# Transformer block with self-attention, cross-attention and a routed mixture of experts

A Trainium2 kernel in raw Bass, and a series of changes to it. Each change is traced through the code, then its result is given.

Four batches of 256 tokens pass through self-attention and cross-attention, each followed by a layer norm, and the rows are then scattered by chosen expert into `sorted_x` in DRAM. Every engine walks the same `ORDER` list of steps, and SP and Pool issue the DMAs. Matmuls fill the PSUM buffers `SA`, `MA`, `SB` and `MB`, which the Scalar and Vector engines empty; named semaphores in `s`, counted per batch or per use, order all of it by hand. The last phase runs 15 tiles of 128 sorted rows, one for each of 8 experts and 7 more whose expert is read at run time, through a gated feed-forward with ping-pong banks `UP[par]`. That phase reuses SBUF of the attention phase as rooms for weights and intermediates.

## The inputs

The reference program's inputs, by name, type and shape:

~~~text
x: float32 [4, 256, 128]
ctx_1024: float32 [4, 256, 128]
L0_attn_qkv_w: float32 [384, 128]
L0_attn_temperature: float32 [16, 1, 1]
L0_attn_proj_w: float32 [128, 128]
L0_attn_proj_b: float32 [128]
L0_xattn_Wq: float32 [128, 128]
L0_xattn_bq: float32 [128]
L0_xattn_Wk: float32 [128, 128]
L0_xattn_bk: float32 [128]
L0_xattn_Wv: float32 [128, 128]
L0_xattn_bv: float32 [128]
L0_xattn_Er: float32 [256, 8]
L0_ffn_router_w: float32 [128, 8]
L0_ffn_router_b: float32 [8]
L0_ffn_w1: float32 [8, 128, 1024]
L0_ffn_b1: float32 [8, 1024]
L0_ffn_w2: float32 [8, 512, 128]
L0_ffn_b2: float32 [8, 128]
~~~

## The kernel

This version passes the check below. Parts that the changes do not touch are left out, as marked.

~~~python
from contextlib import ExitStack
import concourse.bass as bass
from concourse import mybir
FP32 = mybir.dt.float32
BF16 = mybir.dt.bfloat16
I32 = mybir.dt.int32
U32 = mybir.dt.uint32
ALU = mybir.AluOpType
ACT = mybir.ActivationFunctionType
AX = mybir.AxisListType
NB, NT, C = 4, 256, 128
H, D = 16, 8
P = 128
TT = NT // P
NTK = NB * TT
HEADS_A_GROUP = 4
NG = H // HEADS_A_GROUP
VW = 32
NTERM = 6
SR = NTERM * D
QB = 32
NQB = NT // QB
E, F = 8, 512
SLOTS = P
NTILE = NB * TT + E - 1
LN_EPS = 1e-5
MASKED = -1e30
ROW = C + 1
REGION = NB * NT
NMORE = NTILE - E
PARKED = NMORE + 1
STAGES = 4
OUTS = 4
BLANK_PIECES, BLANK_ROWS = 4, 9
WARMING = 18
def steps_of(text):
    return tuple((stage, step, int(batch)) for stage, step, batch in (x.split(".") for x in text.split()))
ORDER = steps_of("""
    A1.qkv.0 A1.qkn.0 A1.qkT.0 A1.qsin.0 A1.k5.0 A1.vcp.0 A1.qkv.1 A1.k4.0 A1.k2.0 A1.d0.0 A1.d1.0 A1.d2.0
    A1.d3.0 A1.d4.0 A1.d5.0 A1.d6.0 A1.d7.0 A1.d8.0 A1.d9.0 A1.d10.0 A2.xpb.0 A1.d11.0 A1.d12.0 A1.d13.0
    A1.d14.0 A2.cx.0 W.v6.0 A1.d15.0 A1.qkn.1 A1.shT.0 A1.qkT.1 W.bl0.0 A1.qsin.1 A2.k2T.0 W.bl1.0 W.u0.0 B.v.0
    A1.k6.0 A2.st0.0 A2.st1.0 A2.st2.0 A2.st3.0 A2.st4.0 A2.st5.0 A2.st6.0 A2.st7.0 A2.pv0.0 A2.pv1.0 A2.st8.0
    A2.st9.0 A2.st10.0 A2.st11.0 A2.nm0.0 A2.st12.0 A1.k1.1 A2.st13.0 A2.st14.0 A2.cx.1 A2.st15.0 A1.k3.1
    A2.pv2.0 A2.pv3.0 A1.d0.1 A1.d1.1 A2.nm1.0 A1.d2.1 W.bl2.0 A1.d3.1 A2.oT.0 A1.d4.1 A2.proj.0 A2.ln1.0
# ... lines 45 to 70 left out
A_FILLS = {"A1.qkv": ("qkv0", "qkv1"), "A1.qkT": ("qkT",), "A2.pv1": ("pv0",), "A2.nm0": ("norm0",), "A2.k2T": ("k2T",),
           "A2.pv3": ("pv1",), "A2.nm1": ("norm1",), "A2.oT": ("oT",), "A2.proj": ("proj",), "A2.x1T": ("x1T",),
           "A2.q2T": ("q2T",), "A1.shT": ("shiftT",)}
B_FILLS = {"B.v": ("v",), **{f"B.tr{q}": (f"tr{q}",) for q in range(NQB)}, "B.pv0": ("pv0",), "B.pv1": ("pv1",),
           "B.nm0": ("norm0",), "B.nm1": ("norm1",), "B.x2T": ("x2T",), "B.lg": ("logits",), "B.rk": ("ranks",)}
def fills(table):
    return [(b, f) for stage, step, b in ORDER for f in table.get(f"{stage}.{step}", ())]
IN_A = {use: n + 1 for n, use in enumerate(fills(A_FILLS))}
IN_B = {use: n + 1 for n, use in enumerate(fills(B_FILLS))}
SCORES = [(name, b, int(step[len(name):])) for stage, step, b in ORDER for name in (step.rstrip("0123456789"),)
          if (stage, name) in (("A1", "d"), ("A2", "st"))]
TURN = {use: n for n, use in enumerate(SCORES)}
def bank_a(name, b, u):
    return TURN[name, b, u] % 2
def pace_points():
    points, last = {}, None
    for stage, step, b in ORDER:
        name, index = step.rstrip("0123456789"), step[len(step.rstrip("0123456789")):]
        if stage == "W":
            points[step] = last
        elif (stage, name) in PACED_BY:
            signal, per_batch, per_step = PACED_BY[stage, name]
            last = (signal, per_batch * b + per_step * (int(index or 0) + 1))
    return points
PACED_BY = {("A1", "qsin"): ("qs_in", 48, 48), ("A1", "d"): ("sa_full", 16, 1), ("A1", "shT"): ("m_in", 16, 16), ("A2", "st"): ("st_full", 16, 1),
            ("A2", "q2T"): ("qz_in", 32, 32), ("B", "sc"): ("sc_full", NQB, 1)}
PACE = pace_points()
def pace_point(step):
    return PACE[step]
def banks_b(qb):
    return (qb,) if qb < NQB // 2 else (2 * (qb % 2), 2 * (qb % 2) + 1)
def a_full(b, use):
    return IN_A[b, use]
def b_full(b, use):
    return IN_B[b, use]
def build(nc, x_rows, x_cols, ctx_cols, wqkv_t, temperature, wproj_t, proj_b, wq_t, bq, wk_t, bk, wv_t, bv,
          er_t, router_w, router_b, w1, b1_cols, w2, b2, out):
    ctx = ExitStack()
    with ctx:
        def one(ap):
            return ap.squeeze(0)
        def sb(name, shape, dt=FP32):
            return ctx.enter_context(nc.sbuf_tensor(name, shape, dt))
        def pb(name, shape, dt=FP32):
            return ctx.enter_context(nc.psum_tensor(name, shape, dt))
        def sem(name):
            return ctx.enter_context(nc.semaphore(name))
        def dram(name, shape, dt=FP32):
            return nc.dram_tensor(name, shape, dt, kind="Internal").ap()
# ... lines 120 to 147 left out
        EW = 400
# ... lines 149 to 190 left out
        Z = sb("Z", [P, H, NT], BF16)
        QZ = sb("QZ", [P, H, NT], BF16)
        KZ = sb("KZ", [P, H, NT], BF16)
# ... lines 194 to 239 left out
        tile_row = sb("tile_row", [P, NMORE], I32)
        QZr = QZ[:, :, :].rearrange("p h t -> p (h t)").bitcast(FP32)
        KZr = KZ[:, :, :].rearrange("p h t -> p (h t)").bitcast(FP32)
        def rooms(tile, spec):
            at, got = 0, []
            for n_, width in spec:
                got.append(tile[:, at:at + n_ * width].rearrange("p (n w) -> p n w", w=width))
                at += n_ * width
            return got
        blank = P2b[:, :, :, :].rearrange("p k h q -> p (k h q)")[:, 0:BLANK_ROWS * ROW].rearrange("p (r c) -> p r c", c=ROW)
        flatP1 = P1[:, :, :, :, :].rearrange("p g k h q -> p (g k h q)")
        flatP2b = P2b[:, :, :, :].rearrange("p k h q -> p (k h q)")
        more_w1 = [half_[:, 0:8, :].rearrange("p h t -> p (h t)").bitcast(FP32) for half_ in (QS0[:, 0:8, :], QS0[:, 8:16, :], KS0)] + [more_room[:, :]]
        more_w2 = [QZ[:, 4 * i:4 * i + 4, :].rearrange("p h t -> p (h t)").bitcast(FP32).rearrange("p (k c) -> p k c", c=C) for i in range(STAGES)]
        xg, = rooms(KZr, ((NTILE, ROW),))
        act_, xgT, y, res3 = rooms(flatP1, ((2, F), (2, P), (OUTS, C), (2, C)))
        sg, = rooms(P2a[:, :, :].rearrange("p h q -> p (h q)"), ((2, F),))
        bias_cols = sb("bias_cols", [P, E, 2 * F // P])
        more_cols = sb("more_cols", [P, NMORE, 2 * F // P])
        b2_row = sb("b2_row", [P, E, C])
        more_b2 = sb("more_b2", [P, STAGES, C])
        xb2 = sb("xb2", [P, 2, C])
        hot = sb("hot", [P, NMORE, E])
        picked = KS2[:, :, :].rearrange("p h t -> p (h t)").bitcast(FP32)[:, 0:NMORE * 2 * F // P * E].rearrange("p (d k e) -> p d k e", k=2 * F // P, e=E)
        st3 = sb("st3", [P, 2, 6])
        mv3 = sb("mv3", [P, 2, 2])
        ve3 = sb("ve3", [P, 2])
        rs3 = sb("rs3", [P, 2])
        token = sb("token", [P, NTILE], I32)
        SA = pb("SA", [P, 2, 512])
        MA = pb("MA", [P, 512])
        SB = pb("SB", [P, 4, 512])
        MB = pb("MB", [P, 512])
        MAb = MA[:, :].bitcast(BF16)
        MBb = MB[:, :].bitcast(BF16)
        UP = ([SA[:, 0, :], SA[:, 1, :]], [SB[:, 0, :], SB[:, 1, :]])
        s = {n: sem(n) for n in (
            "wqkv_in", "w_in", "temp_in", "c_in", "er_in", "fill", "v1_fill", "ident_ok", "consts", "er_split", "er_stacked", "bigw",
            "dchain", "pchain",
            "ma_full", "ma_free", "mb_full", "mb_free",
            "xT_in", "xtok_in", "n2_ok", "n2c_ok", "rn_ok", "qkn_ok", "v1_ok", "xpb_ok", "spa_ok", "pa_out", "qs_in",
            "stack_fill", "sa_full", "negm1_ok", "m_out", "m_in", "st_full", "exp1", "ve1_ok", "rs1_ok", "x1_ok",
            "cT_in", "spk_ok", "spq_ok", "pk_out", "pq_out", "z_fill", "kz_fill", "kz_in", "qz_in", "z_ok", "sc_full", "copied", "maxed", "shifted",
            "exp2", "ve2_ok", "rs2_ok", "x2_ok",
            "oh_ok", "slot_ok", "row_known", "te_ok", "scat", "bias_in", "more_cols_ok", "more_in0", "more_in1", "more_in2", "more_in3", "xb2_ok",
            "xg_in0", "xg_in1", "xg_in2", "xg_in3", "xgT_full", "xgT_ok", "gate_full", "up_full", "sg_ok", "act_ok", "down_full", "res3_ok", "st3_ok", "mv3_ok",
            "ve3_ok", "rs3_ok", "x3_ok", "o_out0", "o_out1", "o_out2", "o_out3",
        )}
        block = ctx.enter_context(nc.Block())
        def scattered(b):
            return 16 * BLANK_PIECES + 16 * TT * b
        def wait(eng, name, value):
            if not (value <= 0):
                eng.wait_ge(s[name], value)
        def turns(steps):
            for stage, step, b in ORDER:
                name, index = step.rstrip("0123456789"), step[len(step.rstrip("0123456789")):]
                if (stage, name) in steps:
                    steps[stage, name](b, *([int(index)] if index else []))
        def tile_steps(*work):
            for turn in range(-1, NTILE + 2):
                for offset, f in work:
                    if 0 <= turn + offset < NTILE:
                        f(turn + offset, (turn + offset) % 2)
        XG_GROUPS = (("xg_in0", 0, 1), ("xg_in1", 1, 3), ("xg_in2", 3, E), ("xg_in3", E, NTILE))
        def group_of(j):
            return next(g_ for g_ in XG_GROUPS if g_[1] <= j < g_[2])
        def wait_rows(eng, j):
            name, first, past = group_of(j)
            wait(eng, name, 16 * (past - first))
        @block.sync
        def _(sp):
            def load(dst, src, name):
                sp.dma_start(dst, src).then_inc(s[name], 16)
# ... lines 314 to 329 left out
            Q_ROWS = (((0, 3, 0),), ((5, 1, 1),), ((3, 2, 1),))
            K_ROWS = (((2, 3, 0),), ((5, 1, 1),), ((0, 2, 1),))
            def write_parts(dst, Sp, which, rows, name):
                for at, n, first in rows:
                    src = Sp[:, 0, which, :].unsqueeze(1).broadcast_to([P, n, NT]) if n == 3 else Sp[:, first:first + n, which, :]
                    load(dst[which, at:at + n].rearrange("w p t -> p w t"), src, name)
            def stack(parts, which):
                return parts[which].rearrange("w (d h) t -> (w d) h t", h=H)
            def half_stack(parts, which, g):
                return parts[which].rearrange("w (d g j) t -> g (w d) j t", g=2, j=H // 2)[g]
            def next_x(b):
                if b + 1 < NB:
                    sp.wait_ge(s["ma_full"], a_full(b, "qkv1"))
                    load(xT[:, :], x_cols[b + 1], "xT_in")
            def q_k_out(b):
                wait(sp, "qs_in", b * 48)
                for part in range(3):
                    sp.wait_ge(s["spa_ok"], 3 * b + part + 1)
                    write_parts(parts_a, SpA, 0, Q_ROWS[part], "pa_out")
                    write_parts(parts_a, SpA, 1, K_ROWS[part], "pa_out")
            def q_k_in(b):
                wait(sp, "st_full", (b - 1) * 16)
                if b == 1:
                    wait(sp, "stack_fill", 1)
# ... lines 354 to 364 left out
            def context(b):
                if b > 0:
                    wait(sp, "mb_full", b_full(b - 1, "v"))
                load(cT[:, :], ctx_cols[b], "cT_in")
            def residual_in(b):
                wait(sp, "xpb_ok", b)
                load(x_tok[:, :, :], x_rows[b], "xtok_in")
            def cross_keys(b):
                wait(sp, "kz_in", b * 32)
                for part in range(3):
                    sp.wait_ge(s["spk_ok"], 3 * b + part + 1)
                    write_parts(parts_b, SpB, 1, K_ROWS[part], "pk_out")
                wait(sp, "sc_full", (b - 1) * NQB)
                if b == 0:
                    wait(sp, "kz_fill", 1)
# ... lines 380 to 382 left out
            def cross_queries(b):
                wait(sp, "qz_in", b * 32)
                for part in range(3):
                    sp.wait_ge(s["spq_ok"], 3 * b + part + 1)
                    write_parts(parts_b, SpB, 0, Q_ROWS[part], "pq_out")
                wait(sp, "sc_full", (b - 1) * NQB)
                if b < 2:
                    sp.wait_ge(s["z_fill"], b + 1)
# ... lines 391 to 399 left out
            })
            sp.wait_ge(s["scat"], scattered(NB))
            for e in range(E):
                load(xg[:, e, :], sorted_x[e * REGION:e * REGION + SLOTS, :], group_of(e)[0])
            sp.wait_ge(s["st_full"], 16 * NB)
            sp.wait_ge(s["sc_full"], NQB * NB)
            sp.wait_ge(s["row_known"], 1)
            sp.wait_ge(s["te_ok"], 1)
            def more_rows(d):
                at = sp.value_load(tile_row[0:1, d:d + 1], min_val=0, max_val=E * REGION + (PARKED - 1) * SLOTS)
                load(xg[:, E + d, :], sorted_x[bass.ds(at, SLOTS), :], group_of(E + d)[0])
            def more_weights(d):
                e = sp.value_load(tile_e[0:1, d:d + 1], min_val=0, max_val=E - 1)
                if d >= STAGES:
                    wait(sp, "down_full", E + d - STAGES + 1)
                    wait(sp, "res3_ok", E + d - STAGES + 1)
                load(more_w1[d % STAGES], one(w1[bass.ds(e, 1)]), f"more_in{d % STAGES}")
                load(more_w2[d % STAGES], one(w2[bass.ds(e, 1)]), f"more_in{d % STAGES}")
                load(more_b2[:, d % STAGES, :], one(b2[bass.ds(e, 1), :]).partition_broadcast(P), f"more_in{d % STAGES}")
            for d in range(NMORE):
                more_rows(d)
            for d in range(NMORE):
                more_weights(d)
            for room in range(OUTS):
                sp.wait_ge(s[f"o_out{room}"], 16 * len(range(room, NTILE, OUTS)))
        @block.gpsimd
        def _(pool):
            n = [0]
            def link(ins):
                ins.then_inc(s["pchain"], 1)
                n[0] += 1
                pool.wait_ge(s["pchain"], n[0])
# ... lines 432 to 440 left out
            store = sorted_x.rearrange("(p k m r) c -> k p m (r c)", p=P, k=BLANK_PIECES, r=BLANK_ROWS)
            def paced(step):
                if pace_point(step):
                    wait(pool, *pace_point(step))
            def blank_store(b, k):
                paced(f"bl{k}")
                pool.dma_start(store[k], blank.rearrange("p r c -> p (r c)").unsqueeze(1).broadcast_to(store[k].shape)).then_inc(s["scat"], 16)
            def up_weights(b, e):
                paced(f"u{e}")
                pool.dma_start(w1_sb[:, e, :], w1[e]).then_inc(s["bigw"], 16)
            def down_weights(b, e):
                paced(f"v{e}")
                if e < 6:
                    pool.wait_ge(s["st_full"], 16 * NB)
                pool.dma_start(w2_sb[:, e, :, :], w2[e]).then_inc(s["bigw"], 16)
            def late_constants(b):
                if b > 0:
# ... lines 458 to 466 left out
            def stack_er(b, k):
                if k == 0:
                    pool.wait_ge(s["er_split"], 1)
                    for half_, at in ((0, 0), (64, 1)):
                        for blk, w in enumerate((1, 2, 0, 0, 0, 1)):
                            pool.dma_start(ErS[half_ + D * blk:half_ + D * blk + D, at:at + NT], er_parts[:, w, :]).then_inc(s["er_stacked"], 16)
                        pool.dma_start(ErS[half_ + SR:half_ + SR + 1, NT + at:NT + at + 140], er_mask[:, NT:NT + 140]).then_inc(s["er_stacked"], 16)
            def root(dst, src, needs, ready, count):
                wait(pool, needs, count)
                g.tensor_tensor(out=dst, in0=src, in1=half[:, 0:src.shape[1]], op=ALU.pow).then_inc(s[ready], 1)
            def add_bias(b):
# ... lines 478 to 481 left out
                g.tensor_tensor(out=xpb[:, :, :], in0=x_tok[:, :, :],
                                in1=pbias[:, :].unsqueeze(1).broadcast_to([P, TT, C]), op=ALU.add).then_inc(s["xpb_ok"], 1)
            def scatter_rows(b):
                pool.wait_ge(s["slot_ok"], b + 1)
                for i in range(TT):
                    pool.indirect_dma_start(out=sorted_x, out_offset=bass.IndirectOffsetOnAxis(ap=slot[:, i:i + 1], axis=0),
                                            in_=x2[:, i, :], in_offset=None).then_inc(s["scat"], 16)
            turns({
                ("A1", "qkT"): late_constants, ("A1", "k"): stack_er,
# ... lines 491 to 495 left out
            })
            def root3(j, par):
                pool.wait_ge(s["ve3_ok"], j + 1)
                g.tensor_tensor(out=rs3[:, par:par + 1], in0=ve3[:, par:par + 1], in1=half[:, 0:1], op=ALU.pow).then_inc(s["rs3_ok"], 1)
# ... lines 500 to 507 left out
        def _(act):
            a = nc.scalar
            def copy(dst, src):
                return a.activation(dst, src, ACT.Copy)
            def a_out(b, use, dst, src):
                wait(act, "ma_full", a_full(b, use))
                copy(dst, src).then_inc(s["ma_free"], 1)
            def b_out(b, use, dst, src):
                wait(act, "mb_full", b_full(b, use))
                copy(dst, src).then_inc(s["mb_free"], 1)
            def qkv_out(b):
                wait(act, "qkn_ok", b)
                wait(act, "v1_ok", b)
                for i in range(TT):
                    a_out(b, f"qkv{i}", qkv[:, i, :], MA[:, 0:3 * C])
                    act.wait_ge(s["ma_free"], a_full(b, f"qkv{i}"))
                    for k in range(2):
                        ins = a.activation(sq[:, 2 * i + k, :], qkv[:, i, k * C:(k + 1) * C], ACT.Square,
                                           accum_out=n2[:, 2 * i + k:2 * i + k + 1])
                ins.then_inc(s["n2_ok"], 1)
            def qkT_out(b):
                wait(act, "spa_ok", 3 * b)
                a_out(b, "qkT", qkT[:, :, :], MA[:, :].rearrange("p (w t) -> p w t", w=2))
            def values(b):
                if b == 0:
                    wait(act, "v1_fill", 1)
                a.activation(V1[:, :, :, 0:D], qkv[:, :, 2 * C:3 * C].rearrange("p t (h d) -> p t h d", d=D), ACT.Copy)\
                    .then_inc(s["v1_ok"], 1)
            def shifts(b):
                wait(act, "m_out", b * 16)
                a_out(b, "shiftT", nmT[:, :], MAb[0:TT * H, 0:P])
            def exp1(b, u):
                hp, kt = divmod(u, 2)
                grp, i = divmod(hp, 2)
                act.wait_ge(s["st_full"], b * 16 + u + 1)
                if u == 8:
                    act.wait_ge(s["ma_full"], a_full(b, "pv0"))
                a.activation(P1[:, grp % 2, kt, 2 * i:2 * i + 2, :].rearrange("p h t -> p (h t)"),
                             SA[:, bank_a("st", b, u), :], ACT.Exp).then_inc(s["exp1"], 1)
            def weighed1(b, grp):
                if grp % 2:
                    a_out(b, f"pv{grp // 2}", OT1[:, :], MA[:, :])
            def rough(qb):
                return Sm if qb in (2, 3) else Sb
            def copy_scores(b, qb):
                act.wait_ge(s["sc_full"], b * NQB + qb + 1)
                if qb in (4, 5):
                    act.wait_ge(s["mb_full"], b_full(b, f"tr{qb - 4}"))
                if qb >= 6:
                    wait(act, "maxed", b * 4 + qb - 5)
                if qb < 2:
                    wait(act, "maxed", b * 4 + qb - 1)
                if qb in (2, 3) and b > 0:
                    wait(act, "mb_full", b_full(b - 1, f"tr{qb + 4}"))
                copy(rough(qb)[:, qb % 2, :], SB[:, banks_b(qb)[0], :]).then_inc(s["copied"], 1)
            def exp2(b, qb):
                act.wait_ge(s["shifted"], b * NQB + qb + 1)
                if b == 0 and qb == 4:
                    act.wait_ge(s["scat"], 16 * BLANK_PIECES)
                qs, at = slice(QB * (qb % 4), QB * (qb % 4) + QB), banks_b(qb)[0]
                if qb < 4:
# ... lines 569 to 582 left out
            a.activation(early[:, :], early[:, :], ACT.Sigmoid)
            def column(j, k):
                return bias_cols[:, j, k:k + 1] if j < E else more_cols[:, j - E, k:k + 1]
            def rows_out(j, par):
                wait(act, "up_full", j - 1)
                act.wait_ge(s["xgT_full"], j + 1)
                copy(xgT[:, par, :], MA[:, 0:P]).then_inc(s["xgT_ok"], 1)
            def gate(j, par):
                if j == 0:
                    wait(act, "bias_in", 32)
                if j == E:
                    wait(act, "more_cols_ok", 1)
                wait(act, "act_ok", j - 1)
                act.wait_ge(s["gate_full"], j + 1)
                for k in range(F // P):
                    q = slice(k * P, (k + 1) * P)
                    a.activation(sg[:, par, q], UP[par][1][:, q], ACT.Sigmoid, bias=column(j, F // P + k))\
                        .then_inc(s["sg_ok"], 1)
            tile_steps((1, rows_out), (0, gate))
        @block.vector
        def _(dve):
            v = nc.vector
            n = [0]
            def link(ins):
                ins.then_inc(s["dchain"], 1)
                n[0] += 1
                dve.wait_ge(s["dchain"], n[0])
            def part_ok(ins, name, number):
                ins.then_inc(s[name], 1)
                wait(dve, name, number)
            def words(tile):
                return tile[:, :, :].rearrange("p h t -> p (h t)").bitcast(U32)
            TWO_ONES = 0x3F803F80
            v.memset(early[:, :], 0.0).then_inc(s["fill"], 1)
            link(v.memset(words(QS0), 0))
            link(v.memset(words(KS0), 0))
            v.memset(words(KS0[96:97, :, :]), TWO_ONES).then_inc(s["fill"], 1)
            dve.wait_ge(s["temp_in"], 16)
            link(v.reciprocal(temp[:, :], temp[:, :]))
            link(v.tensor_scalar(trow[:, :, :], temp[:, :].unsqueeze(1).broadcast_to([P, D, H]), 1.0 / D, None, ALU.mult))
            def value_ones(values_, name):
                link(v.memset(values_[:, :, :, :], 0.0))
                v.memset(values_[:, :, :, D:D + 1], 1.0).then_inc(s[name], 1)
            def split_er():
# ... lines 627 to 632 left out
                v.tensor_tensor(out=er_parts[:, 2, :], in0=er_rest[:, :], in1=er_parts[:, 1, :], op=ALU.subtract)\
                    .then_inc(s["er_split"], 1)
            def cross_query_rows(tile):
                v.memset(words(tile), TWO_ONES).then_inc(s["z_fill"], 1)
            def cross_key_rows():
                v.memset(words(KZ), 0)
                v.memset(words(KS2), 0).then_inc(s["kz_fill"], 1)
            def second_stacks():
                link(v.memset(words(QS1), 0))
                link(v.memset(words(KS1), 0))
                v.memset(words(KS1[96:97, :, :]), TWO_ONES).then_inc(s["stack_fill"], 1)
# ... lines 644 to 654 left out
            def constants(b, k):
                (split_er, lambda: cross_query_rows(Z), cross_key_rows, small_constants, lambda: value_ones(V2, "fill"),
                 second_stacks, lambda: cross_query_rows(QZ))[k]()
            def split(p, whole, rest, ready, b):
                part_ok(v.tensor_copy(p[0], whole), ready, 3 * b + 1)
                link(v.tensor_tensor(out=rest, in0=whole, in1=p[0], op=ALU.subtract))
                part_ok(v.tensor_copy(p[1], rest), ready, 3 * b + 2)
                v.tensor_tensor(out=p[2], in0=rest, in1=p[1], op=ALU.subtract).then_inc(s[ready], 1)
            def layer_norm(b, r, st, mv, ve, rs, dst, ntiles, ve_ok, rs_ok, done):
                for t in range(ntiles):
                    link(v.bn_stats(st[:, t, :], r[:, t, :]))
# ... lines 666 to 668 left out
                link(ins)
                v.tensor_scalar(ve[:, :], mv[:, :, 1], LN_EPS, None, ALU.add).then_inc(s[ve_ok], 1)
                wait(dve, rs_ok, b + 1)
                for t in range(ntiles):
                    ins = v.tensor_scalar(dst[:, t, 0:C], r[:, t, :], mv[:, t, 0:1], rs[:, t:t + 1], ALU.subtract, ALU.mult)
                ins.then_inc(s[done], 1)
            def normalise(box, rden, dst):
                link(v.reciprocal(rden, box[:, :, :, D]))
                return v.tensor_tensor(out=dst, in0=box[:, :, :, 0:D],
                                       in1=rden.unsqueeze(3).broadcast_to([P, box.shape[1], box.shape[2], D]), op=ALU.mult)
            def clamp_norms(b):
                dve.wait_ge(s["n2_ok"], b + 1)
                v.tensor_scalar(n2c[:, :], n2[:, :], 1e-24, None, ALU.max).then_inc(s["n2c_ok"], 1)
# ... lines 682 to 692 left out
            def split_q_k(b):
                dve.wait_ge(s["ma_free"], a_full(b, "qkT"))
                wait(dve, "pa_out", b * 96)
                split([SpA[:, k, :, :] for k in range(3)], qkT[:, :, :], restA[:, :, :], "spa_ok", b)
            def maxima(b, u):
                hp, qt = divmod(u, 2)
                dve.wait_ge(s["sa_full"], b * 16 + u + 1)
                v.tensor_reduce(out=negm1[:, qt, :, hp], in_=SA[:, bank_a("d", b, u), :].rearrange("p (g k) -> p g k", g=2),
                                axis=AX.X, op=ALU.max, negate=True).then_inc(s["negm1_ok"], 1)
            def norm1(b, pair):
                dve.wait_ge(s["ma_full"], a_full(b, f"norm{pair}"))
                normalise(MA[:, :].rearrange("p (q h w) -> p q h w", q=TT, w=VW), rden1[:, :, :],
                          O1[:, :, 64 * pair:64 * pair + 64].rearrange("p q (h d) -> p q h d", d=D)).then_inc(s["ma_free"], 1)
            def residual1(b):
                dve.wait_ge(s["ma_full"], a_full(b, "proj"))
                dve.wait_ge(s["xpb_ok"], b + 1)
                v.tensor_tensor(out=res1[:, :, :], in0=MA[:, 0:NT].rearrange("p (t c) -> p t c", t=TT), in1=xpb[:, :, :],
                                op=ALU.add).then_inc(s["ma_free"], 1)
            def ln1(b, _):
                dve.wait_ge(s["ma_free"], a_full(b, "proj"))
                layer_norm(b, res1, st1, mv1, ve1, rs1, x1s[b % 2], TT, "ve1_ok", "rs1_ok", "x1_ok")
# ... lines 714 to 726 left out
            def values2(b):
                dve.wait_ge(s["mb_full"], b_full(b, "v"))
                v.tensor_tensor(out=V2[:, :, :, 0:D], in0=MB[:, 0:NT].rearrange("p (t h d) -> p t h d", t=TT, d=D),
                                in1=bv_row[:, :].rearrange("p (h d) -> p h d", d=D).unsqueeze(1).broadcast_to([P, TT, H, D]),
                                op=ALU.add).then_inc(s["mb_free"], 1)
            def one_half(b, q):
                z = Zs[b % 2][:, :, q]
                v.tensor_tensor(out=z, in0=z, in1=parity[:, q].unsqueeze(1).broadcast_to([P, H, q.stop - q.start]), op=ALU.mult).then_inc(s["z_ok"], 1)
            def first_queries(b):
                dve.wait_ge(s["qz_in"], b * 32 + 32)
                one_half(b, slice(0, 2 * QB))
            def other_queries(b):
                one_half(b, slice(2 * QB, NT))
            def max_tiles(b, qb):
                if qb >= 4:
                    dve.wait_ge(s["copied"], b * NQB + qb + 1)
                    dve.wait_ge(s["mb_full"], b_full(b, f"tr{qb - 2}"))
                    v.tensor_tensor(out=Sm[:, qb % 2, :], in0=SB[:, 2 * (qb % 2) + 1, :], in1=Sb[:, qb % 2, :],
                                    op=ALU.max).then_inc(s["maxed"], 1)
            def maxima2(b, qb):
                dve.wait_ge(s["mb_full"], b_full(b, f"tr{qb}"))
                v.tensor_reduce(out=negm2[:, qb, :], in_=MBb[:, 0:512].rearrange("p (c k) -> p c k", c=4), axis=AX.X,
                                op=ALU.max, negate=True).then_inc(s["mb_free"], 1)
            def norm2(b, qt):
                dve.wait_ge(s["mb_full"], b_full(b, f"norm{qt}"))
                normalise(MB[:, :].rearrange("p (o h w) -> p o h w", o=1, w=VW), rden2[:, :].unsqueeze(1),
                          O2[:, qt, :].rearrange("p (o h d) -> p o h d", o=1, d=D)).then_inc(s["mb_free"], 1)
            def ln2(b, _):
                dve.wait_ge(s["mb_free"], b_full(b, "norm1") + 1)
                link(v.tensor_tensor(out=res2[:, :, :], in0=O2[:, :, :], in1=x1s[b % 2][:, :, :], op=ALU.add))
                wait(dve, "scat", scattered(b))
                link(v.tensor_scalar(x2[:, :, C], x2[:, :, C], float(NT), None, ALU.add))
                layer_norm(b, res2, st2, mv2, ve2, rs2, x2, TT, "ve2_ok", "rs2_ok", "x2_ok")
            def bc(ap, axis, shape):
                return ap.unsqueeze(axis).broadcast_to(shape)
            TE = [P, TT, E]
            def choose(b):
                dve.wait_ge(s["mb_full"], b_full(b, "logits"))
                v.tensor_tensor(out=logits[:, :, :], in0=MB[:, 0:TT * E].rearrange("p (t e) -> p t e", t=TT),
                                in1=bc(rb_row[:, :], 1, TE), op=ALU.add).then_inc(s["mb_free"], 1)
                dve.wait_ge(s["mb_free"], b_full(b, "logits") + 1)
                link(v.tensor_reduce(out=mx[:, :], in_=logits[:, :, :], axis=AX.X, op=ALU.max))
# ... lines 769 to 771 left out
                link(v.tensor_tensor(out=oh[:, :, :], in0=bc(iota_e[:, :], 1, TE), in1=bc(first[:, :], 2, TE), op=ALU.is_equal))
                v.tensor_copy(ohb[:, :, :], oh[:, :, :]).then_inc(s["oh_ok"], 1)
            def place(b):
                dve.wait_ge(s["mb_full"], b_full(b, "ranks"))
                link(v.tensor_tensor(out=pos[:, :, :], in0=MB[:, 0:TT * E].rearrange("p (t e) -> p t e", e=E), in1=bc(start[:, :], 1, TE), op=ALU.add))
                link(v.tensor_tensor(out=mine[:, :, :], in0=pos[:, :, :], in1=oh[:, :, :], op=ALU.mult))
                link(v.tensor_reduce(out=slotf[:, :], in_=mine[:, :, :], axis=AX.X, op=ALU.add))
                v.tensor_copy(slot[:, :], slotf[:, :]).then_inc(s["slot_ok"], 1)
                link(v.tensor_tensor(out=start[:, :], in0=MB[:, TT * E:(TT + 1) * E], in1=start[:, :], op=ALU.add))
                v.tensor_tensor(out=cnt[:, :], in0=MB[:, TT * E:(TT + 1) * E], in1=cnt[:, :], op=ALU.add).then_inc(s["mb_free"], 1)
                dve.wait_ge(s["mb_free"], b_full(b, "ranks") + 1)
            value_ones(V1, "v1_fill")
# ... lines 784 to 800 left out
            v.scalar_tensor_tensor(out=tile_row[:, :], in0=iota_t[:, :], scalar=float(SLOTS), in1=skipped[:, :],
                                   op0=ALU.mult, op1=ALU.add).then_inc(s["row_known"], 1)
            link(v.tensor_reduce(out=tef[:, :], in_=le[:, :, :], axis=AX.X, op=ALU.add))
            v.tensor_scalar(tile_e[:, :], tef[:, :], float(E - 1), None, ALU.min).then_inc(s["te_ok"], 1)
            link(v.tensor_scalar(tef7[:, :], tef[:, :], float(E - 1), float(E), ALU.min, ALU.subtract))
            link(v.tensor_tensor(out=hot[:, :, :], in0=bc(tef7[:, :], 2, [P, NMORE, E]), in1=bc(iota_e[:, :], 1, [P, NMORE, E]), op=ALU.is_equal))
            dve.wait_ge(s["bias_in"], 32)
            by_k = [P, NMORE, 2 * F // P, E]
            link(v.tensor_tensor(out=picked, in0=bc(hot[:, :, :], 2, by_k), in1=bc(bias_cols[:, :, :].rearrange("p e k -> p k e"), 1, by_k), op=ALU.mult))
            v.tensor_reduce(out=more_cols[:, :, :], in_=picked, axis=AX.X, op=ALU.add).then_inc(s["more_cols_ok"], 1)
            wait(dve, "more_cols_ok", 1)
            def column(j, k):
                return bias_cols[:, j, k:k + 1] if j < E else more_cols[:, j - E, k:k + 1]
            def glu(j, par):
                wait(dve, "down_full", j - 1)
                dve.wait_ge(s["up_full"], j + 1)
                for k in range(F // P):
                    q = slice(k * P, (k + 1) * P)
                    dve.wait_ge(s["sg_ok"], j * (F // P) + k + 1)
                    ins = v.scalar_tensor_tensor(out=act_[:, par, q], in0=UP[par][0][:, q], scalar=column(j, k),
                                                 in1=sg[:, par, q], op0=ALU.add, op1=ALU.mult)
                ins.then_inc(s["act_ok"], 1)
            def residual3(j, par):
                wait(dve, "x3_ok", j - 1)
                wait_rows(dve, j)
                if j >= E:
                    dve.wait_ge(s[f"more_in{(j - E) % STAGES}"], 48 * ((j - E) // STAGES + 1))
                v.tensor_tensor(out=xb2[:, par, :], in0=xg[:, j, 0:C], in1=b2_row[:, j, :] if j < E else more_b2[:, (j - E) % STAGES, :],
                                op=ALU.add).then_inc(s["xb2_ok"], 1)
                dve.wait_ge(s["xb2_ok"], j + 1)
                dve.wait_ge(s["down_full"], j + 1)
                v.tensor_tensor(out=res3[:, par, :], in0=SB[:, 2 + par, 0:C], in1=xb2[:, par, :], op=ALU.add).then_inc(s["res3_ok"], 1)
                dve.wait_ge(s["res3_ok"], j + 1)
                v.bn_stats(st3[:, par, :], res3[:, par, :]).then_inc(s["st3_ok"], 1)
                dve.wait_ge(s["st3_ok"], j + 1)
                v.memset(pad[:, :], 0.0)
                v.bn_aggr(mv3[:, par, :], st3[:, par, :]).then_inc(s["mv3_ok"], 1)
                dve.wait_ge(s["mv3_ok"], j + 1)
                v.tensor_scalar(ve3[:, par:par + 1], mv3[:, par, 1:2], LN_EPS, None, ALU.add).then_inc(s["ve3_ok"], 1)
            def norm3(j, par):
                wait(dve, f"o_out{j % OUTS}", 16 * (j // OUTS))
                dve.wait_ge(s["rs3_ok"], j + 1)
                name, first, past = group_of(j)
# ... lines 844 to 850 left out
        def _(pe):
            mm = nc.tensor.matmul
            def tr(dst, src, idn):
                return nc.tensor.transpose(dst, src, idn)
            def a_box(b, use):
                wait(pe, "ma_free", a_full(b, use) - 1)
            def b_box(b, use):
                wait(pe, "mb_free", b_full(b, use))
            def project_x(b):
                pe.wait_ge(s["xT_in"], b * 16 + 16)
                for i in range(TT):
                    a_box(b, f"qkv{i}")
                    mm(MA[:, 0:3 * C], xT[:, i * P:(i + 1) * P], wqkv[:, :], start=True, stop=True).then_inc(s["ma_full"], 1)
# ... lines 864 to 870 left out
            def score_bank(name, b, u):
                turn = TURN[name, b, u]
                if turn >= 2:
                    last_name, last_b, last_u = SCORES[turn - 2]
                    wait(pe, {"d": "negm1_ok", "st": "exp1"}[last_name], last_b * 16 + last_u + 1)
                return turn % 2
            def scores1(b, u):
                hp, qt = divmod(u, 2)
                if u == 0:
                    pe.wait_ge(s["qs_in"], b * 48 + 48)
                bank = score_bank("d", b, u)
                for i in range(2):
                    last = mm(SA[:, bank, i * NT:(i + 1) * NT], QSs[b % 2][0:2 * SR, i * (H // 2) + hp, qt * P:(qt + 1) * P], KSs[b % 2][0:2 * SR, hp, :],
                              start=True, stop=True)
                last.then_inc(s["sa_full"], 1)
            def transpose_shifts(b):
                pe.wait_ge(s["negm1_ok"], b * 16 + 16)
                a_box(b, "shiftT")
                tr(MAb[0:TT * H, 0:P], negm1[:, :, :, :].rearrange("p q g j -> p (q g j)"), identb[:, :]).then_inc(s["ma_full"], 1)
            def scores_t(b, u):
                hp, kt = divmod(u, 2)
                if u == 0:
                    pe.wait_ge(s["m_in"], b * 16 + 16)
                bank = score_bank("st", b, u)
                mm(SA[:, bank, :], KSs[b % 2][:, hp, kt * P:(kt + 1) * P], QSs[b % 2][:, hp:H:H // 2, :], start=True, stop=True).then_inc(s["st_full"], 1)
            def weigh1(b, grp):
                if grp == 0:
# ... lines 898 to 915 left out
            def transpose_rows(src):
                for i in range(TT):
                    last = tr(MA[:, i * P:(i + 1) * P], src[:, i, :], ident[:, :])
                return last
            def o_to_cols(b):
                a_box(b, "oT")
                transpose_rows(O1).then_inc(s["ma_full"], 1)
# ... lines 923 to 927 left out
            def x1_to_cols(b):
                pe.wait_ge(s["x1_ok"], b + 1)
                a_box(b, "x1T")
                transpose_rows(x1s[b % 2]).then_inc(s["ma_full"], 1)
            def project_q2(b):
                a_box(b, "q2T")
                mm(MA[:, 0:NT], wq[:, :], x1T[:, :], start=True, stop=True).then_inc(s["ma_full"], 1)
            def project_k2(b):
                pe.wait_ge(s["cT_in"], b * 16 + 16)
                a_box(b, "k2T")
                mm(MA[:, 0:NT], wk[:, :], cT[:, :], start=True, stop=True).then_inc(s["ma_full"], 1)
# ... lines 939 to 978 left out
            def weigh2(b, qt):
                wait(pe, "exp2", b * NQB + 4 * qt + 4)
                b_box(b, f"pv{qt}")
                for grp in range(NG):
# ... lines 983 to 1008 left out
            def rank(b):
                pe.wait_ge(s["oh_ok"], b + 1)
                b_box(b, "ranks")
                mm(MB[:, 0:TT * E], before[:, :], ohb[:, :, :].rearrange("p t e -> p (t e)"), start=True, stop=False, skip_group_check=True)
# ... lines 1013 to 1016 left out
            def cross_constants(b):
                if b == 0:
                    pe.wait_ge(s["fill"], 4)
                    pe.wait_ge(s["er_stacked"], 16 * 14)
            def first_weights(b):
                if b == 0:
                    pe.wait_ge(s["w_in"], 16 * 5)
                    pe.wait_ge(s["fill"], 2)
# ... lines 1025 to 1031 left out
                ("B", "rk"): rank,
            })
            pe.wait_ge(s["ma_free"], len(IN_A))
            for _ in range(WARMING):
                mm(MA[:, :], identb[:, :], Z[:, 0:2, :].rearrange("p h t -> p (h t)"), start=True, stop=True)
            pe.wait_ge(s["bigw"], 16 * 2 * E)
            def rows_to_cols(j, par):
                wait(pe, "xgT_ok", j)
                wait_rows(pe, j)
                tr(MA[:, 0:P], xg[:, j, 0:C], ident[:, :]).then_inc(s["xgT_full"], 1)
            def up(j, par):
                if j >= E:
                    pe.wait_ge(s[f"more_in{(j - E) % STAGES}"], 48 * ((j - E) // STAGES + 1))
                wait(pe, "act_ok", j - 1)
                pe.wait_ge(s["xgT_ok"], j + 1)
                weights = w1_sb[:, j, :] if j < E else more_w1[(j - E) % STAGES]
                for bank, first, full in ((1, F, "gate_full"), (0, 0, "up_full")):
                    for k in range(F // P):
                        at = first + k * P
                        last = mm(UP[par][bank][:, k * P:(k + 1) * P], weights[:, at:at + P], xgT[:, par, :], start=True, stop=True)
                    last.then_inc(s[full], 1)
            def down(j, par):
                wait(pe, "res3_ok", j - 1)
                pe.wait_ge(s["act_ok"], j + 1)
                weights = w2_sb[:, j, :, :] if j < E else more_w2[(j - E) % STAGES]
                for k in range(F // P):
                    last = mm(SB[:, 2 + par, 0:C], act_[:, par, k * P:(k + 1) * P], weights[:, k, :],
                              start=(k == 0), stop=(k == F // P - 1))
                last.then_inc(s["down_full"], 1)
            tile_steps((0, up), (1, rows_to_cols), (-1, down))
def kernel(**inputs):
    import numpy as np
    import concourse.bacc as bacc
    from concourse.bass_utils import run_bass_kernel_spmd as run
    def cols(a):
        return np.asarray(a).transpose(0, 2, 1)
    def by_part(w):
        w = np.asarray(w)
        return w.reshape((H, D) + w.shape[1:]).swapaxes(0, 1).reshape(w.shape)
    def even_odd_heads(w):
        w = np.asarray(w)
        return w.reshape((H // 2, 2, -1) + w.shape[1:]).swapaxes(0, 1).reshape(w.shape)
# ... lines 1074 to 1099 left out
    args = [nc.dram_tensor("in_" + k, a.shape, FP32, kind="ExternalInput").ap() for k, a in arrays.items()]
    out = nc.dram_tensor("out", (NB, NT, C), FP32, kind="ExternalOutput").ap()
# ... lines 1102 to 1105 left out
~~~

## The check

Each version is built for the chip and then run in the instruction-level simulator with its race detector on. The run must end, and the outputs must be finite and agree with the reference within bounds. A version can fail by a data race (a PSUM bank conflict among them), a semaphore race, a deadlock, NaN or inf, wrong values, a read of memory that it has not written, or a refusal by the build. The simulator fills memory that was never written with NaN and refuses most reads of bytes that still belong to an earlier tile.

## Change 1, to the kernel above

~~~diff
--- before.py
+++ after.py
@@ -252,7 +252,7 @@
         more_w1 = [half_[:, 0:8, :].rearrange("p h t -> p (h t)").bitcast(FP32) for half_ in (QS0[:, 0:8, :], QS0[:, 8:16, :], KS0)] + [more_room[:, :]]
         more_w2 = [QZ[:, 4 * i:4 * i + 4, :].rearrange("p h t -> p (h t)").bitcast(FP32).rearrange("p (k c) -> p k c", c=C) for i in range(STAGES)]
         xg, = rooms(KZr, ((NTILE, ROW),))
-        act_, xgT, y, res3 = rooms(flatP1, ((2, F), (2, P), (OUTS, C), (2, C)))
+        act_, xgT, y, res3, raised = rooms(flatP1, ((2, F), (2, P), (OUTS, C), (2, C), (2, F // 2)))
         sg, = rooms(P2a[:, :, :].rearrange("p h q -> p (h q)"), ((2, F),))
         bias_cols = sb("bias_cols", [P, E, 2 * F // P])
         more_cols = sb("more_cols", [P, NMORE, 2 * F // P])
@@ -282,7 +282,7 @@
             "cT_in", "spk_ok", "spq_ok", "pk_out", "pq_out", "z_fill", "kz_fill", "kz_in", "qz_in", "z_ok", "sc_full", "copied", "maxed", "shifted",
             "exp2", "ve2_ok", "rs2_ok", "x2_ok",
             "oh_ok", "slot_ok", "row_known", "te_ok", "scat", "bias_in", "more_cols_ok", "more_in0", "more_in1", "more_in2", "more_in3", "xb2_ok",
-            "xg_in0", "xg_in1", "xg_in2", "xg_in3", "xgT_full", "xgT_ok", "gate_full", "up_full", "sg_ok", "act_ok", "down_full", "res3_ok", "st3_ok", "mv3_ok",
+            "xg_in0", "xg_in1", "xg_in2", "xg_in3", "xgT_full", "xgT_ok", "gate_full", "up_full", "sg_ok", "raised_ok", "act_ok", "down_full", "res3_ok", "st3_ok", "mv3_ok",
             "ve3_ok", "rs3_ok", "x3_ok", "o_out0", "o_out1", "o_out2", "o_out3",
         )}
         block = ctx.enter_context(nc.Block())
@@ -598,6 +598,10 @@
                     q = slice(k * P, (k + 1) * P)
                     a.activation(sg[:, par, q], UP[par][1][:, q], ACT.Sigmoid, bias=column(j, F // P + k))\
                         .then_inc(s["sg_ok"], 1)
+                act.wait_ge(s["up_full"], j + 1)
+                for k in range(F // P // 2, F // P):
+                    ins = a.activation(raised[:, par, k * P - F // 2:(k + 1) * P - F // 2], UP[par][0][:, k * P:(k + 1) * P], ACT.Identity, bias=column(j, k))
+                ins.then_inc(s["raised_ok"], 1)
             tile_steps((1, rows_out), (0, gate))
         @block.vector
         def _(dve):
@@ -814,11 +818,14 @@
             def glu(j, par):
                 wait(dve, "down_full", j - 1)
                 dve.wait_ge(s["up_full"], j + 1)
-                for k in range(F // P):
+                for k in range(F // P // 2):
                     q = slice(k * P, (k + 1) * P)
                     dve.wait_ge(s["sg_ok"], j * (F // P) + k + 1)
-                    ins = v.scalar_tensor_tensor(out=act_[:, par, q], in0=UP[par][0][:, q], scalar=column(j, k),
-                                                 in1=sg[:, par, q], op0=ALU.add, op1=ALU.mult)
+                    v.scalar_tensor_tensor(out=act_[:, par, q], in0=UP[par][0][:, q], scalar=column(j, k),
+                                           in1=sg[:, par, q], op0=ALU.add, op1=ALU.mult)
+                dve.wait_ge(s["sg_ok"], (j + 1) * (F // P))
+                dve.wait_ge(s["raised_ok"], j + 1)
+                ins = v.tensor_tensor(out=act_[:, par, F // 2:], in0=raised[:, par, :], in1=sg[:, par, F // 2:], op=ALU.mult)
                 ins.then_inc(s["act_ok"], 1)
             def residual3(j, par):
                 wait(dve, "x3_ok", j - 1)
~~~

The bias add for the second half of the up columns moves to the Scalar engine, which writes it into a new room `raised`, and `glu` then finishes that half with one `tensor_tensor`. Two things are to be checked: whether the Scalar engine's reads of `UP[par][0]` are ordered against every conflicting access to that bank, and whether `raised[:, par, :]` stays intact from `gate`'s write until `glu` reads it.

For tile 0, `UP[0][0]` is `SA[:, 0, :]`, one 2 KiB bank on 128 partitions. PE fills it before `up_full` reaches 1 and refills it for tile 2 only after `act_ok` reaches 1, so PE is ordered against both readers. DVE reads columns 0 to 255 after `up_full` >= 1 and, for k = 0, `sg_ok` >= 1, which the first sigmoid supplies. ACT reads columns 256 to 511 after the same `up_full` >= 1, four and five instructions behind that sigmoid.

DVE's wait on `raised_ok` stands behind both its own bank reads, and ACT waits for nothing that DVE signals in between. The k = 0 `scalar_tensor_tensor` can thus run beside the `ACT.Identity` at k = 3. The PSUM page of the Trainium skill makes two engines in one bank and quadrant a collision, reads and disjoint columns included.

`raised` takes elements 2048 to 2559 of `flatP1`, behind `res3`. `gate` waits `act_ok` >= j - 1, signalled by the read of tile j - 2, and `glu` waits `raised_ok` >= j + 1. The room is intact; the bank is raced.

Verdict: it fails with a data race.

Result: the version failed with a data race.

~~~text
PsumBankConflict: PSUM bank conflict (core 0): DVE READ(SA) and the earlier Activation READ(SA) both use PSUM bank 0, partitions 0-31, and nothing orders them: the earlier instruction is Activation instruction #201 and engine DVE is only synchronized with Activation instructions through #196. Two engines may not access one 2048-byte PSUM bank within the same 32-partition quadrant at the same time, reads included and whether or not their bytes overlap (here partitions 0-127 on Activation and 0-127 on DVE): the bank is one single-ported RAM per partition and the hardware does not arbitrate. On trn2 the NEFF runs to completion and NRT reports TRAINIUM_NC_ERROR_TYPE_PSUM_COLLISION (NRT_EXEC_COMPLETED_WITH_ERR, code 1004), a colliding read can return corrupted data and a colliding Activation or DVE write is mostly dropped; measured for every pairing of a PE write, an Activation read or write and a DVE read or write in one block, clean across quadrants and across banks. Order the two with a semaphore wait, or put them on different banks. (neuron-cc's scheduler fences such pairs, in a pass concourse does not run; Tile serializes the accesses to each PSUM bank.)
[cut]
~~~

## Change 2, to the kernel above

~~~diff
--- before.py
+++ after.py
@@ -249,15 +249,21 @@
         blank = P2b[:, :, :, :].rearrange("p k h q -> p (k h q)")[:, 0:BLANK_ROWS * ROW].rearrange("p (r c) -> p r c", c=ROW)
         flatP1 = P1[:, :, :, :, :].rearrange("p g k h q -> p (g k h q)")
         flatP2b = P2b[:, :, :, :].rearrange("p k h q -> p (k h q)")
-        more_w1 = [half_[:, 0:8, :].rearrange("p h t -> p (h t)").bitcast(FP32) for half_ in (QS0[:, 0:8, :], QS0[:, 8:16, :], KS0)] + [more_room[:, :]]
-        more_w2 = [QZ[:, 4 * i:4 * i + 4, :].rearrange("p h t -> p (h t)").bitcast(FP32).rearrange("p (k c) -> p k c", c=C) for i in range(STAGES)]
+        def as_fp32(tile):
+            return tile[:, :, :].rearrange("p h t -> p (h t)").bitcast(FP32)
+        wide, narrow = 2 * F, F // P * C
+        more_w1 = [as_fp32(QS0)[:, 0:wide], as_fp32(QS0)[:, wide:2 * wide], as_fp32(KS0)[:, 0:wide], more_room[:, :]] \
+            + [flatP2b[:, i * wide:(i + 1) * wide] for i in range(3)]
+        more_w2 = [room.rearrange("p (k c) -> p k c", c=C) for room in
+                   [as_fp32(QZ)[:, i * narrow:(i + 1) * narrow] for i in range(4)]
+                   + [flatP2b[:, 3 * wide + i * narrow:3 * wide + (i + 1) * narrow] for i in range(2)] + [as_fp32(Z)[:, 2 * narrow:3 * narrow]]]
+        more_b2 = as_fp32(KS2)[:, wide:wide + NMORE * C].rearrange("p (d c) -> p d c", c=C)
         xg, = rooms(KZr, ((NTILE, ROW),))
         act_, xgT, y, res3 = rooms(flatP1, ((2, F), (2, P), (OUTS, C), (2, C)))
         sg, = rooms(P2a[:, :, :].rearrange("p h q -> p (h q)"), ((2, F),))
         bias_cols = sb("bias_cols", [P, E, 2 * F // P])
         more_cols = sb("more_cols", [P, NMORE, 2 * F // P])
         b2_row = sb("b2_row", [P, E, C])
-        more_b2 = sb("more_b2", [P, STAGES, C])
         xb2 = sb("xb2", [P, 2, C])
         hot = sb("hot", [P, NMORE, E])
         picked = KS2[:, :, :].rearrange("p h t -> p (h t)").bitcast(FP32)[:, 0:NMORE * 2 * F // P * E].rearrange("p (d k e) -> p d k e", k=2 * F // P, e=E)
@@ -281,7 +287,7 @@
             "stack_fill", "sa_full", "negm1_ok", "m_out", "m_in", "st_full", "exp1", "ve1_ok", "rs1_ok", "x1_ok",
             "cT_in", "spk_ok", "spq_ok", "pk_out", "pq_out", "z_fill", "kz_fill", "kz_in", "qz_in", "z_ok", "sc_full", "copied", "maxed", "shifted",
             "exp2", "ve2_ok", "rs2_ok", "x2_ok",
-            "oh_ok", "slot_ok", "row_known", "te_ok", "scat", "bias_in", "more_cols_ok", "more_in0", "more_in1", "more_in2", "more_in3", "xb2_ok",
+            "oh_ok", "slot_ok", "row_known", "te_ok", "scat", "bias_in", "more_cols_ok", "more_in0", "more_in1", "more_in2", "more_in3", "more_in4", "more_in5", "more_in6", "xb2_ok",
             "xg_in0", "xg_in1", "xg_in2", "xg_in3", "xgT_full", "xgT_ok", "gate_full", "up_full", "sg_ok", "act_ok", "down_full", "res3_ok", "st3_ok", "mv3_ok",
             "ve3_ok", "rs3_ok", "x3_ok", "o_out0", "o_out1", "o_out2", "o_out3",
         )}
@@ -410,12 +416,9 @@
                 load(xg[:, E + d, :], sorted_x[bass.ds(at, SLOTS), :], group_of(E + d)[0])
             def more_weights(d):
                 e = sp.value_load(tile_e[0:1, d:d + 1], min_val=0, max_val=E - 1)
-                if d >= STAGES:
-                    wait(sp, "down_full", E + d - STAGES + 1)
-                    wait(sp, "res3_ok", E + d - STAGES + 1)
-                load(more_w1[d % STAGES], one(w1[bass.ds(e, 1)]), f"more_in{d % STAGES}")
-                load(more_w2[d % STAGES], one(w2[bass.ds(e, 1)]), f"more_in{d % STAGES}")
-                load(more_b2[:, d % STAGES, :], one(b2[bass.ds(e, 1), :]).partition_broadcast(P), f"more_in{d % STAGES}")
+                load(more_w1[d], one(w1[bass.ds(e, 1)]), f"more_in{d}")
+                load(more_w2[d], one(w2[bass.ds(e, 1)]), f"more_in{d}")
+                load(more_b2[:, d, :], one(b2[bass.ds(e, 1), :]).partition_broadcast(P), f"more_in{d}")
             for d in range(NMORE):
                 more_rows(d)
             for d in range(NMORE):
@@ -824,8 +827,8 @@
                 wait(dve, "x3_ok", j - 1)
                 wait_rows(dve, j)
                 if j >= E:
-                    dve.wait_ge(s[f"more_in{(j - E) % STAGES}"], 48 * ((j - E) // STAGES + 1))
-                v.tensor_tensor(out=xb2[:, par, :], in0=xg[:, j, 0:C], in1=b2_row[:, j, :] if j < E else more_b2[:, (j - E) % STAGES, :],
+                    dve.wait_ge(s[f"more_in{j - E}"], 48)
+                v.tensor_tensor(out=xb2[:, par, :], in0=xg[:, j, 0:C], in1=b2_row[:, j, :] if j < E else more_b2[:, j - E, :],
                                 op=ALU.add).then_inc(s["xb2_ok"], 1)
                 dve.wait_ge(s["xb2_ok"], j + 1)
                 dve.wait_ge(s["down_full"], j + 1)
@@ -1041,10 +1044,10 @@
                 tr(MA[:, 0:P], xg[:, j, 0:C], ident[:, :]).then_inc(s["xgT_full"], 1)
             def up(j, par):
                 if j >= E:
-                    pe.wait_ge(s[f"more_in{(j - E) % STAGES}"], 48 * ((j - E) // STAGES + 1))
+                    pe.wait_ge(s[f"more_in{j - E}"], 48)
                 wait(pe, "act_ok", j - 1)
                 pe.wait_ge(s["xgT_ok"], j + 1)
-                weights = w1_sb[:, j, :] if j < E else more_w1[(j - E) % STAGES]
+                weights = w1_sb[:, j, :] if j < E else more_w1[j - E]
                 for bank, first, full in ((1, F, "gate_full"), (0, 0, "up_full")):
                     for k in range(F // P):
                         at = first + k * P
@@ -1053,7 +1056,7 @@
             def down(j, par):
                 wait(pe, "res3_ok", j - 1)
                 pe.wait_ge(s["act_ok"], j + 1)
-                weights = w2_sb[:, j, :, :] if j < E else more_w2[(j - E) % STAGES]
+                weights = w2_sb[:, j, :, :] if j < E else more_w2[j - E]
                 for k in range(F // P):
                     last = mm(SB[:, 2 + par, 0:C], act_[:, par, k * P:(k + 1) * P], weights[:, k, :],
                               start=(k == 0), stop=(k == F // P - 1))
~~~

Each of the seven extra tiles gets its own weight rooms, `more_b2` row and `more_in` semaphore, and `more_weights` no longer waits for a room to come free. Two things are to be checked: whether all earlier use of `P2b`, `Z` and `KS2` is ordered before the loads into them, and whether the new rooms lie inside their buffers and apart from everything live there, `picked` and the warming reads included.

SP passes `sp.wait_ge(s["scat"], scattered(NB))` before any load in `more_weights`. `scattered(4)` is 64 + 128 = 192, the whole sum of four blank stores and eight row scatters, so every read of `blank` has ended. The last scatters follow `slot_ok` 4, hence `place(3)`, which waits for the `ranks` fill of batch 3. The TensorE page of the Trainium skill has matmuls complete in program order; `weigh2` of batch 3, which waits `exp2` up to 32, precedes that fill. `sc_full` 32 closes the scores on `Z` and `KS2`.

`wide` is 1024 and `narrow` 512. `flatP2b` gives 0 to 4095, which is 2 key tiles x 16 heads x 128 queries. `Z` gives fp32 columns 1024 to 1535 of 2048; the warming reads of `Z[:, 0:2, :]` cover 0 to 255. In `KS2`, a cross-key stack like `KZ` with 2048 columns, `picked` ends at 447 and `more_b2` spans 1024 to 1919.

Each list holds seven rooms, each loaded once. Three loads of 16 make the 48 awaited on `more_in{d}`.

Verdict: it passes the check.

Result: the version passed the check.

## Change 3, on top of change 2

~~~diff
--- before.py
+++ after.py
@@ -29,7 +29,6 @@
 REGION = NB * NT
 NMORE = NTILE - E
 PARKED = NMORE + 1
-STAGES = 4
 OUTS = 4
 BLANK_PIECES, BLANK_ROWS = 4, 9
 WARMING = 18
@@ -88,17 +87,20 @@
         name, index = step.rstrip("0123456789"), step[len(step.rstrip("0123456789")):]
         if stage == "W":
             points[step] = last
-        elif (stage, name) in PACED_BY:
-            signal, per_batch, per_step = PACED_BY[stage, name]
-            last = (signal, per_batch * b + per_step * (int(index or 0) + 1))
+        elif (stage, step) in PACED_BY or (stage, name) in PACED_BY:
+            signal, per_batch, per_step, at_first = PACED_BY.get((stage, step)) or PACED_BY[stage, name]
+            last = (signal, per_batch * b + per_step * int(index or 0) + at_first)
     return points
-PACED_BY = {("A1", "qsin"): ("qs_in", 48, 48), ("A1", "d"): ("sa_full", 16, 1), ("A1", "shT"): ("m_in", 16, 16), ("A2", "st"): ("st_full", 16, 1),
-            ("A2", "q2T"): ("qz_in", 32, 32), ("B", "sc"): ("sc_full", NQB, 1)}
+PACED_BY = {("A1", "qsin"): ("qs_in", 64, 0, 0), ("A1", "d"): ("sa_full", 16, 1, 1), ("A1", "shT0"): ("m_in0", 16, 0, 16),
+            ("A1", "shT1"): ("m_in1", 16, 0, 16), ("A2", "st"): ("st_full", 16, 1, 1), ("A2", "q2T"): ("qz_in", 32, 0, 32),
+            ("B", "sc"): ("sc_full", NQB, 1, 1)}
 PACE = pace_points()
 def pace_point(step):
     return PACE[step]
 def banks_b(qb):
     return (qb,) if qb < NQB // 2 else (2 * (qb % 2), 2 * (qb % 2) + 1)
+def column_a(g, j):
+    return 8 * (j // 4) + 4 * g + j % 4
 def a_full(b, use):
     return IN_A[b, use]
 def b_full(b, use):
~~~

The constant `STAGES` is removed, `PACED_BY` entries gain a fourth number and may be keyed by a full step name, and a helper `column_a` is added. Two things are to be checked: whether each `qs_in` count that `pace_points` now yields is a sound one for `paced` to wait on, and whether every signal that it yields for the steps in `ORDER` names a semaphore in `s`.

`("A1", "qsin")` now yields `("qs_in", 64 * b)`. The semaphore itself moves by 48 a batch: `q_k_out` waits `b * 48`, and `scores1` waits `b * 48 + 48`. Each `load` adds 16 on completion and waits for nothing, so batch 1 takes `qs_in` from 48 through 64 and 80 to 96. In `ORDER`, `A1.qsin.1` is followed by `A2.k2T.0`, which is not paced, and then `W.bl1.0`; Pool's `paced("bl1")` waits for 64.

That count lies inside batch 1's group. The DMA page of the Trainium skill says loads in flight on one semaphore fill each other's counts, so 64 does not tell which load has landed. The wait can be met by different loads, which is a semaphore race. For this store only the pacing would vary on a chip, since `blank_store` reads `blank` and not the stacks.

The keys `shT0` and `shT1` match no step, because `ORDER` writes `A1.shT`, and `transpose_shifts` takes no index. `m_in0` and `m_in1` are therefore never yielded. `W.bl0` takes `sa_full` 16 from `A1.d15.0`. Every yielded signal, `qs_in`, `sa_full`, `st_full`, `qz_in` or `sc_full`, is in `s`.

Verdict: it fails with a semaphore race.

Result: the version failed with a semaphore race.

~~~text
SemaphoreRace: Pool (I-570) waits for semaphore $128 qs_in >= 64, which can be met by SP (I-103) (incremented it to 64) and also by SP (I-105) (incremented it to 96): on hardware the wait may pass after either.
~~~
